# A change to a kernel

A Trainium2 kernel in raw Bass. Each change is traced through the code before it is run; then its result is given, and at the end why.

## The inputs

The reference program's inputs, by name, type and shape:

~~~text
x: float32 [128, 128, 128]
adj: float32 [128, 128, 128]
L0_gnn_W1: float32 [5, 128, 256]
L0_gnn_b1: float32 [5, 256]
L0_gnn_W2: float32 [5, 256, 128]
L0_gnn_b2: float32 [5, 128]
L0_gnn_fusion_w: float32 [5]
L0_ffn_Wr: float32 [128, 8]
L0_ffn_br: float32 [8]
L0_ffn_ln_g: float32 [8, 128]
L0_ffn_ln_b: float32 [8, 128]
L0_ffn_W1: float32 [8, 128, 512]
L0_ffn_b1: float32 [8, 512]
L0_ffn_W2: float32 [8, 512, 128]
L0_ffn_b2: float32 [8, 128]
~~~

## The kernel

This version passes the check below. Parts that the changes do not touch are left out, as marked.

~~~python
from contextlib import ExitStack
import concourse.bass as bass
import numpy as np
from concourse import mybir
ALU = mybir.AluOpType
ACT = mybir.ActivationFunctionType
AX_X = mybir.AxisListType.X
F32 = mybir.dt.float32
F16 = mybir.dt.float16
BF16 = mybir.dt.bfloat16
I32 = mybir.dt.int32
B = N = D = 128
GROUPS = [[(0, 25)], [(0, 9)], [(0, 1), (9, 6)], [(6, 3), (12, 3)], [(3, 3), (9, 3)]]
SIZE = [sum(c for _, c in r) for r in GROUPS]
BATCHES = [4, 8, 16, 16, 16]
OFF = [sum(SIZE[:g]) for g in range(6)]
OFF2 = [sum(s * s for s in SIZE[:g]) for g in range(6)]
NG = SIZE[0]
COLS = OFF[5]
HID = 256
ROWS = [BATCHES[g] * SIZE[g] for g in range(5)]
QUADS = [(g, q) for g in range(5) for q in range(B // BATCHES[g] // 4)]
NQ = len(QUADS)
E, H = 8, 512
HC = H // 128
PAIRS = E * (E - 1) // 2
CH = 32
CHUNKS = [(32, 32), (64, 32), (96, 32), (16, 16), (0, 16)]
NC = len(CHUNKS)
FOURS = [(c, j) for c in range(NC) for j in range(CHUNKS[c][1] // 4)]
FIRST4 = [FOURS.index((c, 0)) for c in range(NC)] + [len(FOURS)]
NORMS_AT = {0: 1, 4: 2, 10: 3}
# ... lines 33 to 38 stand in the diff
REGION = B * N // 128 + 1
DUMMY = PAIRS * REGION
TILES = B * N // 128 + PAIRS
RING = 12
AHEAD = 2
BACK = 2
UNITS = 2 * RING
WRING = 8
BLOCK = 4 * H + D
TABLE = TILES + AHEAD
EPS = 1e-5
S64 = 64.0
S4096 = S64 * S64
NOWHERE = 1 << 20
NEG = -1e30
def build(nc, x, adj, gW1, gb1, gW2, gb2, fusion, Wr, br, ln_g, ln_b, W1, b1, W2, b2, out):
    with ExitStack() as ctx:
        def sb(name, shape, dt=F32):
            return ctx.enter_context(nc.sbuf_tensor(name, shape, dt))
        def sem(name):
            return ctx.enter_context(nc.semaphore(name))
        xg_dram = [nc.dram_tensor(f"xg{g}", [B, SIZE[g] * D], F32).ap() for g in range(5)]
        nt_dram = [nc.dram_tensor(f"nt{g}", [B, SIZE[g] ** 2], F32).ap() for g in range(5)]
        go_dram = [nc.dram_tensor(f"go{g}", [B, SIZE[g] * D], F32).ap() for g in range(5)]
        pay_dram = nc.dram_tensor("pay_rows", [(DUMMY + 1) * 128, ROW], F32).ap()
        out_rows = out.rearrange("b n d -> (b n) d")
        bank = [ctx.enter_context(nc.psum_tensor(f"bank{i}", [128, 512], F32)) for i in range(8)]
        pay = sb("pay", [128, N, ROW])
        slot = sb("slot", [128, N], I32)
        deg = sb("deg", [128, 6, COLS])
# ... lines 69 to 88 left out
        brb = sb("brb", [128, E])
        rev = sb("rev", [128, E])
        logit = sb("logit", [128, CH, E])
        small = sb("small", [128, 16, CH])
        pairs = sb("pairs", [128, PAIRS])
        onehot = sb("onehot", [128, PAIRS * CH], BF16)
        running = sb("running", [128, PAIRS * CH], BF16)
        restart = {n: sb(f"restart{n}", [128, PAIRS * n], BF16) for n in sorted({n for _, n in CHUNKS})}
        rank = sb("rank", [128, PAIRS * CH])
        scratch = rank
        pick = scratch[:, 0:CH * E].rearrange("p (n e) -> p n e", e=E)
        score = scratch[:, CH * E:2 * CH * E].rearrange("p (n e) -> p n e", e=E)
        inpair = scratch[0:PAIRS, 0:TABLE]
        ahead = scratch[0:PAIRS, TABLE:2 * TABLE]
        seen = sb("seen", [128, NC + 1, PAIRS], BF16)
        ones16 = sb("ones16", [128, 128], BF16)
        below = sb("below", [128, 128], BF16)
        ident = sb("ident", [128, 128])
        vrow = sb("vrow", [1, 3, PAIRS])
        one = sb("one", [1, 1])
        tri = sb("tri", [PAIRS, PAIRS])
        tline = sb("tline", [PAIRS, TABLE])
        tcnt = sb("tcnt", [PAIRS, 8])
        tint = sb("tint", [PAIRS, 2], I32)
        experts = sb("experts", [1, TABLE, 2], I32)
        place_of = sb("place_of", [1, TABLE], I32)
        padrow = sb("padrow", [1, 2, PAIRS])
        padint = sb("padint", [1, PAIRS], I32)
        padding = sb("padding", [128, ROW])
        stage = sb("stage", [128, E * H * 2])
        w1f = stage[:, 0:E * H].rearrange("p (e h) -> p e h", e=E)
        w2f = stage[:, E * H:2 * E * H].rearrange("p (e c d) -> p e c d", e=E, c=HC)
        split_w = sb("split_w", [128, E * BLOCK // 2])
        blocks_w = split_w[:, :].bitcast(F16).rearrange("p (e w) -> p e w", e=E)
# ... lines 123 to 129 stand in the diff
        pick64 = last_block[0:E, H + 2 * D:H + 4 * D].rearrange("p (a m) -> p a m", a=2)
        xn = split_w[:, 0:NG * D].rearrange("p (i d) -> p i d", d=D)
        at0 = NG * D
        adjs = split_w[:, at0:at0 + NG * NG]
        at0 += NG * NG
        acomp = split_w[:, at0:at0 + OFF2[5]]
        at0 += OFF2[5]
        nt_sb = split_w[:, at0:at0 + OFF2[5]]
        lng = sb("lng", [128, E])
        lnb = sb("lnb", [128, E])
        g64 = sb("g64", [128, E])
# ... lines 141 to 145 left out
        flat = pay[:, :, :].rearrange("p n r -> p (n r)")
# ... lines 147 to 161 left out
        assert at[0] <= N * ROW
        in_graph = [sem(f"in_graph{k}") for k in range(3)]
        in_adj = sem("in_adj")
        in_gw = sem("in_gw")
        in_chunk = [sem(f"in_chunk{c}") for c in range(NC - 1)]
        in_router = sem("in_router")
        in_experts = sem("in_experts")
        in_b2 = sem("in_b2")
        xg_out = sem("xg_out")
# ... lines 171 to 178 stand in the diff
        pads_out = sem("pads_out")
        consts = sem("consts")
        zeros = sem("zeros")
        vec = sem("vec")
        act_own = sem("act_own")
        norm_ready = sem("norm_ready")
        xn_done = sem("xn_done")
        var_ready = sem("var_ready")
        root_ready = sem("root_ready")
        deg_ready = sem("deg_ready")
        nt_done = sem("nt_done")
        fmax_ready = sem("fmax_ready")
        fexp_ready = sem("fexp_ready")
        bd_ready = sem("bd_ready")
        z_ready = sem("z_ready")
        zs_ready = sem("zs_ready")
        h_ready = sem("h_ready")
        hs_ready = sem("hs_ready")
        s_ready = sem("s_ready")
        ss_ready = sem("ss_ready")
# ... lines 199 to 206 stand in the diff
        yT_ready = sem("yT_ready")
        logits_ready = sem("logits_ready")
        logits_taken = sem("logits_taken")
        gap_ready = sem("gap_ready")
        exp_ready = sem("exp_ready")
        hot_ready = sem("hot_ready")
        rank_ready = sem("rank_ready")
        rank_taken = sem("rank_taken")
# ... lines 215 to 226 stand in the diff
        vcol_ready = sem("vcol_ready")
        member_ready = sem("member_ready")
        trow_ready = sem("trow_ready")
        table_ready = sem("table_ready")
        in_tile = [sem(f"in_tile{i}") for i in range(RING)]
        out_tile = [sem(f"out_tile{i}") for i in range(RING)]
        xin_own = sem("xin_own")
        xin_ready = sem("xin_ready")
        xt_ready = sem("xt_ready")
# ... lines 236 to 246 left out
        def load_values(ap, engine, max_val):
            return nc.values_load_multi_w_load_instructions(
                ap, engines=[engine], min_val=0, max_val=max_val,
                skip_runtime_bounds_check_because="the counts that the entries are computed from bound them")[1]
        def load_one(ap, engine, max_val):
            return load_values(ap, engine, max_val)[0]
        def write_padding(engine, kind, first):
            engine.wait_ge(table_ready, 1)
            for p in range(first, PAIRS, 2):
# ... lines 256 to 261 stand in the diff
            return t[:, OFF2[g]:OFF2[g + 1]].rearrange("p (i j) -> p i j", j=SIZE[g])
        def x_bank(s):
            return bank[s % 2][:, 0:D].bitcast(F16)
        @block.sync
        def _(sp):
            for k, (a, b) in enumerate(((0, 9), (9, 17), (17, NG))):
                sp.dma_start(pay[:, a:b, 0:D], x[:, a:b, :]).then_inc(in_graph[k], 16)
                if a == 0:
                    sp.dma_start(adjs[:, :].rearrange("p (i j) -> p i j", j=NG), adj[:, 0:NG, 0:NG]).then_inc(in_adj, 16)
            c0, n0 = CHUNKS[0]
            sp.dma_start(pay[:, c0:c0 + n0, 0:D], x[:, c0:c0 + n0, :]).then_inc(in_chunk[0], 16)
            sp.wait_ge(wr_zero, 1)
            sp.dma_start(wr[:, 0:E], Wr).then_inc(in_router, 16)
            sp.dma_start(brb[:, :], br.rearrange("(o e) -> o e", o=1).to_broadcast([128, E])).then_inc(in_router, 16)
# ... lines 276 to 282 left out
            def write_group(g):
                to = 0
                for first, count in GROUPS[g]:
                    sp.dma_start(xg_dram[g][:, to * D:(to + count) * D],
                                 xn[:, first:first + count, :].rearrange("p i d -> p (i d)")).then_inc(xg_out, 16)
                    to += count
# ... lines 289 to 291 left out
            def load_pack(i):
                g, q = QUADS[i]
# ... lines 294 to 310 left out
            for c in (1, 2):
                c0, n = CHUNKS[c]
                sp.dma_start(pay[:, c0:c0 + n, 0:D], x[:, c0:c0 + n, :]).then_inc(in_chunk[c], 16)
            sp.dma_start(pay[:, NG:CH, 0:D], x[:, NG:CH, :]).then_inc(in_chunk[3], 16)
            sp.wait_ge(xg_out, 16 * sum(len(r) for r in GROUPS))
            sp.wait_ge(nt_out, 16 * 5)
            done = 0
            for i, (g, q) in enumerate(QUADS):
                p = ROWS[g]
                if i + 2 < NQ:
                    load_pack(i + 2)
                if i == 2:
                    sp.dma_start(w1f, W1.rearrange("e d h -> d e h")).then_inc(in_experts, 16)
                if 3 <= i < 3 + HC:
                    c = i - 3
                    sp.dma_start(w2f[:, :, c, :], W2[:, c * 128:(c + 1) * 128, :].rearrange("e p d -> p e d"))\
                        .then_inc(in_experts, 16)
                if i == 3 + HC:
                    with nc.allow_non_contiguous_dma(reason="small columns of scales and biases"):
                        sp.dma_start(lng[:, :], ln_g.rearrange("e d -> d e")).then_inc(in_experts, 16)
                        sp.dma_start(lnb[:, :], ln_b.rearrange("e d -> d e")).then_inc(in_experts, 16)
                    sp.dma_start(b1f, b1).then_inc(in_experts, 16)
                sp.wait_ge(gpost_ready, i + 1)
# ... lines 334 to 344 stand in the diff
            sp.wait_ge(consts, 1)
            sp.dma_start(pay_dram[DUMMY * 128:(DUMMY + 1) * 128, :], padding[:, :]).then_inc(pads_out, 16)
            write_padding(sp, mybir.EngineType.SP, 0)
            sp.wait_ge(pads_out, 16 * (PAIRS + 1))
            sp.wait_ge(rows_out, 16 * N)
            def load_tile(t, s, round_):
                r = load_one(place_of[0:1, bass.ds(t, 1)], mybir.EngineType.SP, DUMMY)
                r = sp.snap(r * 128)
# ... lines 353 to 365 left out
        def _(pool):
            nc.gpsimd.memset(wr[:, :], 0.0).then_inc(wr_zero, 1)
            nc.gpsimd.memset(padding[:, :], 0.0).then_inc(zeros, 1)
            nc.gpsimd.memset(ones16[:, :], 1.0).then_inc(zeros, 1)
# ... lines 370 to 375 left out
            nc.gpsimd.memset(ones64[:, :], S64).then_inc(zeros, 1)
            nc.gpsimd.memset(pick64, 0.0).then_inc(zeros, 1)
            nc.gpsimd.memset(seen[:, 0, :], 0.0).then_inc(zeros, 1)
# ... lines 379 to 388 left out
            nc.gpsimd.affine_select(out=tri[:, :], in_=tri[:, :], compare_op=ALU.is_ge, fill=0.0, base=0,
                                    pattern=[[1, PAIRS]], channel_multiplier=-1)
# ... lines 391 to 397 left out
            nc.gpsimd.iota(pay[:, :, TOKEN:TOKEN + 1].bitcast(I32), pattern=[[1, N], [0, 1]], base=0, channel_multiplier=N)
            for dst, pattern, base, mult in (
                (rev[:, :], [[-1, E]], E, 0), (pairs[:, :], [[1, PAIRS]], 0, 0),
                (tline[:, :], [[1, TABLE]], 0, 0), (vrow[:, 2, :], [[REGION, PAIRS]], -2 * DUMMY, 0),
                (padrow[:, 0, :], [[REGION * 128, PAIRS]], 0, 0),
# ... lines 403 to 405 left out
            first = 0
            for a in range(E - 1):
                k = E - 1 - a
                nc.gpsimd.memset(vrow[:, 0, first:first + k], float(a))
                nc.gpsimd.iota(vrow[:, 1, first:first + k], pattern=[[1, k]], base=a + 1, channel_multiplier=0,
                               allow_small_or_imprecise_dtypes=True)
                first += k
            nc.gpsimd.memset(one[:, :], 1.0).then_inc(consts, 1)
            pool.wait_ge(in_adj, 16)
            nc.gpsimd.tensor_scalar(adjs[:, 0:NG * NG:NG + 1], adjs[:, 0:NG * NG:NG + 1], 1.0, None, ALU.add)\
                .then_inc(adj_diag, 1)
            pool.wait_ge(adj_diag, 1)
            whole = adjs[:, :].rearrange("p (i j) -> p i j", j=NG)
            for g in range(5):
                row = 0
                for i0, ni in GROUPS[g]:
                    col = 0
                    for j0, nj in GROUPS[g]:
                        last = nc.gpsimd.tensor_copy(square(g)[:, row:row + ni, col:col + nj],
                                                     whole[:, i0:i0 + ni, j0:j0 + nj])
# ... lines 426 to 437 stand in the diff
                pool.sem_inc(row_seen, 1)
                if n is not None:
                    pool.wait_ge(xt_ready, n)
                    pool.sem_inc(row_seen, 1)
                nc.gpsimd.tensor_scalar(xnt[s % 2][:, 1:D], prow[s % RING][:, 1:D], prow[s % RING][:, RSTD:RSTD + 1],
                                        prow[s % RING][:, NBIAS:NBIAS + 1], ALU.mult, ALU.add).then_inc(xin_own, 1)
                own = 2 * t + 1
                pool.wait_ge(xin_own, own)
# ... lines 446 to 448 left out
                nc.gpsimd.tensor_tensor(xsplit[s % 2][:, D:2 * D], xnt[s % 2], xsplit[s % 2][:, 0:D], ALU.subtract)\
# ... lines 450 to 458 left out
            for k in range(2):
                nc.gpsimd.memset(xnt[k][:, 0:1], S64).then_inc(zeros, 1)
# ... lines 461 to 475 left out
        def _(act):
            own = [0]
            def link(ins):
                own[0] += 1
                ins.then_inc(act_own, 1)
                act.wait_ge(act_own, own[0])
# ... lines 482 to 485 left out
            for j in range(NG // 2, NG):
                last = nc.scalar.activation(xn[:, j, :], pay[:, j, 0:D], ACT.Identity, bias=ln[:, 0, 5, j:j + 1],
                                            scale=ln[:, 0, 2, j:j + 1])
# ... lines 489 to 497 left out
            def normalise(k):
# ... lines 499 to 502 left out
                for n in range(4):
                    m = 4 * j + n
                    last = nc.scalar.activation(y[:, k % 2, n, :], pay[:, CHUNKS[c][0] + m, 0:D], ACT.Identity,
                                                bias=ln[:, (c + 1) % 2, 5, m:m + 1], scale=ln[:, (c + 1) % 2, 2, m:m + 1])
                last.then_inc(y_ready, 1)
            def take_yT(k):
# ... lines 509 to 511 left out
                nc.scalar.activation(yT[:, k % 2, :], bank[5 + k % 2][:, :], ACT.Copy).then_inc(yT_ready, 1)
# ... lines 513 to 527 left out
            def quad(i):
                g, q = QUADS[i]
# ... lines 530 to 532 left out
                    act.wait_ge(s_ready, i - 1)
                for c in range(2):
                    last = nc.scalar.activation(hs[:, i % 2, c, 0:p4], bank[1 + c][:, 0:p4], ACT.Relu,
                                                bias=gb1s[:, g, c:c + 1])
                last.then_inc(hs_ready, 1)
                if i >= 1:
                    post(i - 1)
            def post(i):
                g, q = QUADS[i]
# ... lines 542 to 554 stand in the diff
                if i in FOURS_AT:
                    fours(FOURS_AT[i])
                if i in ROUTE_AT:
                    gap_exp(ROUTE_AT[i])
# ... lines 559 to 573 stand in the diff
            def gelu(v, n):
                act.wait_ge(hid_ready, n)
                act.wait_ge(split_ready, n)
                nc.scalar.activation(hid[v % 4], bank[2 + v % 4][:, :], ACT.Gelu, scale=1.0 / S4096).then_inc(gelu_ready, 1)
            def high(v, n):
                act.wait_ge(gelu_ready, n)
                act.wait_ge(e_ready, n)
                nc.scalar.activation(hh[v % 4], hid[v % 4], ACT.Copy, scale=S64).then_inc(high_ready, 1)
            act.sem_inc(gelu_ready, 1)
# ... lines 583 to 600 left out
        def _(pe):
            pe.wait_ge(consts, 1)
            pe.wait_ge(in_router, 32)
            def transposes(k):
# ... lines 605 to 608 left out
                for n in range(4):
                    last = nc.tensor.transpose(bank[5 + k % 2][:, n * 128:(n + 1) * 128], y[:, k % 2, n, :], ident[:, :])
                last.then_inc(yt_ready, 1)
            def logits(k):
                c, j = FOURS[k]
                pe.wait_ge(yT_ready, k + 1)
                if j == 0 and c >= 1:
                    pe.wait_ge(logits_taken, c)
                for n in range(4):
                    col = (4 * j + n) * E
                    last = nc.tensor.matmul(bank[7][:, col:col + LOGW], yT[:, k % 2, n * 128:(n + 1) * 128], wr[:, :],
# ... lines 620 to 626 left out
            def ranks(c):
                pe.wait_ge(hot_ready, c + 1)
                half, n = PAIRS // 2, CHUNKS[c][1]
                for b in range(2):
                    s = slice(b * half, (b + 1) * half)
                    o = bank[5 + b][:, 0:half * n].rearrange("p (a n) -> p a n", n=n)
                    nc.tensor.matmul(o, below[:, :], by_pair(onehot, n)[:, s, :], start=True, stop=False)
                    nc.tensor.matmul(o, ones16[:, :], by_pair(running, n)[:, s, :], start=False, stop=False)
                    last = nc.tensor.matmul(o, ones16[:, :],
                                            seen[:, c, s].rearrange("p (a o) -> p a o", o=1).to_broadcast([128, half, n]),
                                            start=False, stop=True)
                last.then_inc(rank_ready, 1)
            def z(i):
                g, q = QUADS[i]
# ... lines 641 to 644 left out
                for k in range(4):
                    last = nc.tensor.matmul(bank[0][:, k * p:(k + 1) * p], xpack[0:p, i % 2, k, :], bd[0:p, i % 3, k, 0:p],
                                            start=True, stop=True)
                last.then_inc(z_ready, 1)
            def h(i):
                g, q = QUADS[i]
# ... lines 651 to 654 left out
                for c in range(2):
                    last = nc.tensor.matmul(bank[1 + c][:, 0:p4], gw1[:, g, c * 128:(c + 1) * 128], zs[:, i % 2, 0:p4],
                                            start=True, stop=True)
                last.then_inc(h_ready, 1)
            def s_(i):
                g, q = QUADS[i]
# ... lines 661 to 664 left out
                for k in range(4):
                    for c in range(2):
                        last = nc.tensor.matmul(bank[3][0:p, k * D:(k + 1) * D], hs[:, i % 2, c, k * p:(k + 1) * p],
                                                gw2[:, g, c, :], start=(c == 0), stop=(c == 1))
                last.then_inc(s_ready, 1)
            def o(i):
                g, q = QUADS[i]
                p = ROWS[g]
                pe.wait_ge(ss_ready, i + 1)
                if i >= 1:
                    pe.wait_ge(gpre_ready, i)
                for k in range(4):
                    last = nc.tensor.matmul(bank[4][0:p, k * D:(k + 1) * D], bd[0:p, i % 3, k, 0:p], ss[0:p, i % 2, k, :],
                                            start=True, stop=True)
                last.then_inc(o_ready, 1)
# ... lines 680 to 688 stand in the diff
            fours((0, 1))
            fours((2, 3))
            pe.wait_ge(in_gw, 16 * 5)
            z(0)
            for i in range(NQ):
                if i - 1 in ROUTE_AT:
                    ranks(ROUTE_AT[i - 1])
                h(i)
                if i >= 1:
                    o(i - 1)
                if i + 1 < NQ:
                    z(i + 1)
                s_(i)
                if i in FOURS_AT:
# ... lines 703 to 714 stand in the diff
            for k in range(3):
                last = nc.tensor.matmul(bank[3][0:PAIRS, 1 + k:2 + k], vrow[:, k, :], one[:, :], start=True, stop=True)
            last.then_inc(tincl_ready, 1)
            pe.wait_ge(member_ready, 1)
            for k in range(3):
# ... lines 720 to 726 stand in the diff
                for part in range(2):
                    last = nc.tensor.transpose(x_bank(s)[:, part * D:(part + 1) * D],
                                               xsplit[s % 2][:, part * D:(part + 1) * D], ident16[:, :])
                last.then_inc(xt_ready, 1)
            def first_layer(v, n):
                if v % 2 == 0:
                    pe.wait_ge(xT_taken, n)
                pe.wait_ge(w_copied, n)
                w, x2 = wbuf[v % WRING], xT[v // 2 % 2]
                for c in range(HC):
                    o = bank[2 + v % 4][:, c * 128:(c + 1) * 128]
# ... lines 738 to 742 left out
            def second_layer(v, n):
# ... lines 744 to 746 left out
                o = bank[6 + v // 2 % 2][:, v % 2 * D:(v % 2 + 1) * D]
                nc.tensor.matmul(o, ones64[:, :], w[:, 2 * H:2 * H + D], start=True, stop=False)
                for c in range(HC):
# ... lines 750 to 753 left out
                    last = nc.tensor.matmul(o, b, wh, start=False, stop=(c == HC - 1))
# ... lines 755 to 779 left out
        def _(dve):
            own = [0]
            V = nc.vector
            def link(ins):
                own[0] += 1
                ins.then_inc(vec, 1)
                dve.wait_ge(vec, own[0])
            def moments(first, count, r):
                for j in range(count):
                    if first == 0 and count == NG and j in (9, 17):
                        dve.wait_ge(in_graph[j // 8], 16)
                    last = V.bn_stats(stat[:, j, :], pay[:, first + j, 0:D])
                link(last)
                me, mo, qe, qo = (stat[:, 0:count, k] for k in (1, 4, 2, 5))
                V.tensor_tensor(mom[:, 0, 0:count], me, mo, ALU.subtract)
                V.tensor_tensor(mom[:, 1, 0:count], me, mo, ALU.add)
                link(V.tensor_tensor(mom[:, 2, 0:count], qe, qo, ALU.add))
                link(V.scalar_tensor_tensor(out=mom[:, 3, 0:count], in0=mom[:, 0, 0:count], scalar=D / 4.0,
                                            in1=mom[:, 0, 0:count], op0=ALU.mult, op1=ALU.mult))
                link(V.tensor_tensor(mom[:, 4, 0:count], mom[:, 2, 0:count], mom[:, 3, 0:count], ALU.add))
# ... lines 800 to 807 left out
            for j in range(NG // 2):
                last = V.tensor_scalar(xn[:, j, :], pay[:, j, 0:D], ln[:, 0, 2, j:j + 1], ln[:, 0, 5, j:j + 1],
                                       ALU.mult, ALU.add)
# ... lines 811 to 814 left out
            for g in range(5):
                last = V.tensor_reduce(deg[:, 0, OFF[g]:OFF[g + 1]], square(g), AX_X, ALU.add)
            link(last)
            link(V.tensor_scalar(deg[:, 1, :], deg[:, 0, :], 0.0, None, ALU.is_equal))
            V.tensor_tensor(deg[:, 2, :], deg[:, 0, :], deg[:, 1, :], ALU.add).then_inc(deg_ready, 1)
            link(V.tensor_scalar(deg[:, 4, :], deg[:, 1, :], -1.0, 1.0, ALU.mult, ALU.add))
# ... lines 821 to 823 left out
            for g in range(5):
                s = SIZE[g]
                inv = deg[:, 3, OFF[g]:OFF[g + 1]].rearrange("p (o n) -> p o n", o=1).to_broadcast([128, s, s])
                last = V.tensor_tensor(square(g, nt_sb), square(g).rearrange("p n m -> p m n"), inv, ALU.mult)
            link(last)
            for g in range(5):
                s = SIZE[g]
                inv = deg[:, 3, OFF[g]:OFF[g + 1]].rearrange("p (m o) -> p m o", o=1).to_broadcast([128, s, s])
                last = V.tensor_tensor(square(g, nt_sb), square(g, nt_sb), inv, ALU.mult)
            last.then_inc(nt_done, 1)
            def norms(c):
                first, count = CHUNKS[c]
                r = (c + 1) % 2
# ... lines 837 to 843 stand in the diff
                dve.wait_ge(root_ready, 3 + 2 * c)
                m = slice(0, count)
                link(V.reciprocal(ln[:, r, 2, m], ln[:, r, 1, m]))
                link(V.tensor_tensor(mom[:, 2, m], ln[:, r, 0, m], ln[:, r, 2, m], ALU.mult))
                V.tensor_tensor(ln[:, r, 3, m], mom[:, 2, m], ln[:, r, 2, m], ALU.mult).then_inc(var_ready, 1)
                V.tensor_scalar(mom[:, 3, m], mom[:, 1, m], -0.5, None, ALU.mult)
                link(V.scalar_tensor_tensor(out=ln[:, r, 5, m], in0=mom[:, 1, m], scalar=-0.5, in1=ln[:, r, 2, m],
                                            op0=ALU.mult, op1=ALU.mult))
                row = pay[:, first:first + count, :]
                dve.wait_ge(root_ready, 4 + 2 * c)
                link(V.reciprocal(mom[:, 4, m], ln[:, r, 4, m]))
                link(V.scalar_tensor_tensor(out=row[:, :, RSTD], in0=mom[:, 4, m], scalar=S64, in1=ln[:, r, 2, m],
                                            op0=ALU.mult, op1=ALU.mult))
                V.tensor_tensor(row[:, :, NBIAS], mom[:, 3, m], row[:, :, RSTD], ALU.mult).then_inc(ln_ready, 1)
            def over(v):
                return v.rearrange("p (n o) -> p n o", o=1).to_broadcast([128, v.shape[1], E])
            def route(c):
                dve.wait_ge(logits_ready, FIRST4[c + 1])
                first, count = CHUNKS[c]
                m = slice(0, count)
                revb = rev[:, :].rearrange("p (o e) -> p o e", o=1).to_broadcast([128, count, E])
                brbb = brb[:, :].rearrange("p (o e) -> p o e", o=1).to_broadcast([128, count, E])
                V.tensor_tensor(logit[:, m, :], bank[7][:, 0:count * E].rearrange("p (n e) -> p n e", e=E), brbb, ALU.add)\
                    .then_inc(logits_taken, 1)
                dve.wait_ge(logits_taken, c + 1)
                for k in range(2):
# ... lines 870 to 873 left out
                    if k == 0:
                        link(V.tensor_tensor(pick[:, m, :], revb, over(small[:, 2, m]), ALU.is_equal))
                        link(V.scalar_tensor_tensor(out=logit[:, m, :], in0=pick[:, m, :], scalar=NEG,
                                                    in1=logit[:, m, :], op0=ALU.mult, op1=ALU.add))
                V.tensor_tensor(small[:, 5, m], small[:, 1, m], small[:, 0, m], ALU.subtract).then_inc(gap_ready, 1)
# ... lines 879 to 881 left out
                V.tensor_scalar(small[:, 10, m], small[:, 7, m], -0.5, E / 2.0, ALU.mult, ALU.add)
                link(V.tensor_tensor(small[:, 11, m], small[:, 7, m], small[:, 8, m], ALU.subtract))
                link(V.scalar_tensor_tensor(out=small[:, 12, m], in0=small[:, 7, m], scalar=E - 1.0,
                                            in1=small[:, 10, m], op0=ALU.add, op1=ALU.mult))
                link(V.scalar_tensor_tensor(out=small[:, 13, m], in0=small[:, 12, m], scalar=-1.0,
                                            in1=small[:, 11, m], op0=ALU.add, op1=ALU.add))
                link(V.tensor_tensor(
                    by_pair(onehot, count), small[:, 13, m].rearrange("p (o n) -> p o n", o=1).to_broadcast([128, PAIRS, count]),
                    pairs[:, :].rearrange("p (a o) -> p a o", o=1).to_broadcast([128, PAIRS, count]), ALU.is_equal))
                flat_size = PAIRS * count
                link(V.tensor_tensor_scan(running[:, 0:flat_size], restart[count][:, :], onehot[:, 0:flat_size], 0.0,
                                          ALU.mult, ALU.add))
                V.tensor_tensor(seen[:, c + 1, :], seen[:, c, :], by_pair(running, count)[:, :, count - 1], ALU.add).then_inc(seen_ready, 1)
                V.tensor_scalar(small[:, 14, m], small[:, 13, m], float(REGION * 128), None, ALU.mult).then_inc(hot_ready, 1)
                dve.wait_ge(exp_ready, c + 1)
                link(V.tensor_scalar(small[:, 10, m], small[:, 6, m], 1.0, S4096, ALU.add, ALU.mult))
                link(V.reciprocal(small[:, 11, m], small[:, 10, m]))
                link(V.tensor_tensor(small[:, 12, m], small[:, 6, m], small[:, 11, m], ALU.mult))
                link(V.tensor_tensor(small[:, 10, m], small[:, 11, m], small[:, 12, m], ALU.subtract))
                link(V.tensor_tensor(small[:, 15, m], small[:, 10, m], small[:, 9, m], ALU.mult))
                row = pay[:, first:first + count, :]
                V.tensor_tensor(row[:, :, WA], small[:, 12, m], small[:, 15, m], ALU.add)
                V.tensor_tensor(row[:, :, WB], small[:, 11, m], small[:, 15, m], ALU.subtract)
            def place(c):
                dve.wait_ge(rank_ready, c + 1)
                half = PAIRS // 2
                first, count = CHUNKS[c]
                m = slice(0, count)
                for b in range(2):
                    s = slice(b * half, (b + 1) * half)
                    last = V.tensor_tensor(by_pair(rank, count)[:, s, :], bank[5 + b][:, 0:half * count].rearrange("p (a n) -> p a n", n=count),
                                           by_pair(onehot, count)[:, s, :], ALU.mult)
                last.then_inc(rank_taken, 1)
                dve.wait_ge(rank_taken, c + 1)
                link(V.tensor_reduce(small[:, 12, m], by_pair(rank, count).rearrange("p a n -> p n a"), AX_X, ALU.add))
# ... lines 917 to 932 stand in the diff
            link(V.reciprocal(fstat[:, 2:3], fstat[:, 1:2]))
            link(V.tensor_scalar(fus[:, :], fus[:, :], fstat[:, 2:3], None, ALU.mult))
            link(V.tensor_tensor(wb2[:, :, :], wb2[:, :, :],
                                 fus[:, :].rearrange("p (g o) -> p g o", o=1).to_broadcast([128, 5, D]), ALU.mult))
            def blocks(i):
                g, q = QUADS[i]
                p, s, n = ROWS[g], SIZE[g], BATCHES[g]
                dve.wait_ge(in_pack[i % 2], 32 * (i // 2 + 1))
# ... lines 941 to 948 left out
            def take_z(i):
                p4 = 4 * ROWS[QUADS[i][0]]
# ... lines 951 to 953 left out
                V.tensor_copy(zs[:, i % 2, 0:p4], bank[0][:, 0:p4]).then_inc(zs_ready, 1)
            def take_s(i):
                p = ROWS[QUADS[i][0]]
# ... lines 957 to 959 left out
                V.tensor_copy(ss[0:p, i % 2, :, :], bank[3][0:p, :].rearrange("p (k d) -> p k d", d=D)).then_inc(ss_ready, 1)
            def take_o(i):
                g = QUADS[i][0]
                p = ROWS[g]
                dve.wait_ge(o_ready, i + 1)
                if i >= 2:
                    dve.wait_ge(go_out[i % 2], 16 * (i // 2))
                V.scalar_tensor_tensor(
                    out=gpost[0:p, i % 2, :, :], in0=bank[4][0:p, :].rearrange("p (k d) -> p k d", d=D),
                    scalar=fus[0:p, g:g + 1],
                    in1=wb2[0:p, g, :].rearrange("p (o d) -> p o d", o=1).to_broadcast([p, 4, D]),
                    op0=ALU.mult, op1=ALU.add).then_inc(gpre_ready, 1)
            def mix_for(e):
                if e == 0:
                    dve.wait_ge(in_experts, 16 * (1 + HC + 3))
                    link(V.tensor_scalar(g64[:, :], lng[:, :], S64, None, ALU.mult))
                elif e >= 2:
                    dve.wait_ge(w1_ready, e - 1)
                V.tensor_scalar(pick64[:, e % 2, 0:1], ident[0:E, e:e + 1], S64, None, ALU.mult)
# ... lines 979 to 989 stand in the diff
            for i in range(NQ):
                if i >= 1 and i + 1 < NQ:
                    blocks(i + 1)
                if i >= 1:
                    take_o(i - 1)
                if i + 1 < NQ:
                    take_z(i + 1)
# ... lines 997 to 1017 stand in the diff
            link(V.tensor_copy(tcnt[:, 2:3], bank[3][0:PAIRS, 0:1]))
            link(V.tensor_tensor(tcnt[:, 3:4], tcnt[:, 2:3], tcnt[:, 1:2], ALU.subtract))
            V.tensor_copy(tcnt[:, 4:6], bank[3][0:PAIRS, 1:3])
            V.tensor_tensor(tcnt[:, 6:7], bank[3][0:PAIRS, 3:4], tcnt[:, 3:4], ALU.subtract)
            V.tensor_scalar(ahead[:, :], tline[:, :], tcnt[:, 3:4], None, ALU.is_ge)
            link(V.tensor_scalar(inpair[:, :], tline[:, :], tcnt[:, 2:3], None, ALU.is_ge))
            V.tensor_tensor(inpair[:, :], ahead[:, :], inpair[:, :], ALU.subtract).then_inc(member_ready, 1)
            dve.wait_ge(trow_ready, 1)
            V.tensor_copy(experts[:, :, :].rearrange("p t k -> p k t"),
                          bank[4][0:1, 0:2 * TABLE].rearrange("p (k t) -> p k t", k=2))
            link(V.scalar_tensor_tensor(out=ahead[0:1, :], in0=bank[4][0:1, 2 * TABLE:3 * TABLE], scalar=2.0 * DUMMY,
# ... lines 1029 to 1040 stand in the diff
            V.tensor_scalar(b2s[0:1, :, :], by_e(b2f[0:1, :]), S64, None, ALU.mult)
            link(V.tensor_scalar(b2hi[32:33, 0:E * D], b2f[32:33, :], S64, None, ALU.mult))
            V.scalar_tensor_tensor(out=b2s[32:33, :, :], in0=by_e(b2f[32:33, :]), scalar=S64, in1=by_e(b2hi[32:33, 0:E * D]),
                                   op0=ALU.mult, op1=ALU.subtract).then_inc(b2_done, 1)
            def copy_weights(t, s):
                pair = load_values(experts[0:1, bass.ds(t, 1), :].rearrange("p t k -> p (t k)"), mybir.EngineType.DVE, E - 1)
                for k in range(2):
                    V.tensor_copy(wbuf[(2 * s + k) % WRING], blocks_w[:, bass.ds(pair[k], 1), :].rearrange("p e w -> p (e w)"))\
                        .then_inc(w_copied, 1)
            def low(v, n):
                dve.wait_ge(high_ready, n)
                V.scalar_tensor_tensor(out=hl[v % 4], in0=hid[v % 4], scalar=S64, in1=hh[v % 4], op0=ALU.mult,
                                       op1=ALU.subtract).then_inc(split_ready, 1)
            def combine(t, s):
                r, b = prow[s % RING], bank[6 + s % 2]
                V.scalar_tensor_tensor(out=orow[s % RING], in0=b[:, 0:D], scalar=r[:, WA:WA + 1], in1=r[:, 0:D],
                                       op0=ALU.mult, op1=ALU.add).then_inc(half_ready, 1)
                dve.wait_ge(half_ready, t + 1)
                V.scalar_tensor_tensor(out=orow[s % RING], in0=b[:, D:2 * D], scalar=r[:, WB:WB + 1], in1=orow[s % RING],
                                       op0=ALU.mult, op1=ALU.add).then_inc(row_ready, 2)
            dve.sem_inc(split_ready, 4)
# ... lines 1062 to 1068 stand in the diff
                dve.wait_ge(e_ready, u + 1)
                if u % 2 == 0:
                    copy_weights(t + 1, t + 1)
                    if t >= 3:
                        combine(t - 3, t - 3)
                if u >= 2:
                    low(u - 2, u + 1)
            with dve.Fori(1, TILES // RING) as i:
                for v in range(UNITS):
# ... lines 1078 to 1108 left out
~~~

## The check

Each version is built for the chip and then run in the instruction-level simulator with its race detector on. The run must end, and the outputs must be finite and agree with the reference within bounds. A version can fail by a data race, a semaphore race, a deadlock, NaN or inf, wrong values, a read of memory that it has not written, or a refusal by the build. The simulator fills memory that was never written with NaN and refuses most reads of bytes that still belong to an earlier tile.

## Change 1, to the kernel above

~~~diff
--- before.py
+++ after.py
@@ -33,6 +33,9 @@
 FOURS_AT = {0: (4, 5), 1: (6, 7), 3: (8, 9), 4: (10, 11), 5: (12, 13), 6: (14, 15),
             7: (16, 17), 8: (18, 19), 9: (20, 21), 10: (22, 23), 12: (24, 25), 13: (26, 27)}
 ROUTE_AT = {2: 0, 7: 1, 11: 2, 14: 3}
+SECOND_AT = 10
+FIRST_AT = 15
+EARLY = NQ - FIRST_AT
 LOGW = 96
 MEAN, NBIAS, RSTD, WA, WB, TOKEN = 0, 128, 129, 130, 131, 132
 ROW = 133
@@ -123,7 +126,6 @@
         w1s = blocks_w[:, :, 0:2 * H].rearrange("p e (t h) -> p e t h", t=2)
         w2s = blocks_w[:, :, 2 * H:4 * H].rearrange("p e (c t d) -> p e c t d", c=HC, t=2)
         b2s = blocks_w[:, :, 4 * H:BLOCK]
-        gl = split_w[:, 0:COLS * D].rearrange("p (i d) -> p i d", d=D)
         last_block = split_w[:, (E - 1) * BLOCK // 2:E * BLOCK // 2]
         b1f = last_block[0:E, 0:H]
         mix = last_block[:, H:H + 2 * D].rearrange("p (a m) -> p a m", a=2)
@@ -171,8 +173,7 @@
         nt_out = sem("nt_out")
         in_pack = [sem(f"in_pack{i}") for i in range(2)]
         go_out = [sem(f"go_out{i}") for i in range(2)]
-        group_out = sem("group_out")
-        in_gl = [sem(f"in_gl{g}") for g in range(5)]
+        summed = sem("summed")
         adj_diag = sem("adj_diag")
         adj_copied = sem("adj_copied")
         wr_zero = sem("wr_zero")
@@ -199,8 +200,6 @@
         o_ready = sem("o_ready")
         gpre_ready = sem("gpre_ready")
         gpost_ready = sem("gpost_ready")
-        gl_added = sem("gl_added")
-        gl_early = sem("gl_early")
         ln_ready = sem("ln_ready")
         y_ready = sem("y_ready")
         yt_ready = sem("yt_ready")
@@ -215,12 +214,14 @@
         slots_ready = sem("slots_ready")
         rows_out = sem("rows_out")
         seen_ready = sem("seen_ready")
-        w_high = sem("w_high")
+        w1_high = sem("w1_high")
+        w2_high = sem("w2_high")
         b2_done = sem("b2_done")
         b2_cleared = sem("b2_cleared")
         mix_ready = sem("mix_ready")
         w1_ready = sem("w1_ready")
-        w_low = sem("w_low")
+        w1_low = sem("w1_low")
+        w2_low = sem("w2_low")
         cnt_ready = sem("cnt_ready")
         ntile_ready = sem("ntile_ready")
         tincl_ready = sem("tincl_ready")
@@ -256,6 +257,8 @@
                 r = load_one(padint[0:1, p:p + 1], kind, DUMMY * 128 - 128)
                 engine.dma_start(pay_dram[bass.ds(r, 128), :], padding[:, :]).then_inc(pads_out, 16)
         block = ctx.enter_context(nc.Block())
+        def w_bank(e):
+            return bank[7] if e < EARLY else bank[e % 2]
         def by_pair(t, count):
             return t[:, 0:PAIRS * count].rearrange("p (a n) -> p a n", n=count)
         def square(g, t=acomp):
@@ -334,11 +337,6 @@
                 rows = go_dram[g].rearrange("b (i d) -> (b i) d", d=D)[q * 4 * p:(q + 1) * 4 * p, :]
                 sp.dma_start(rows.rearrange("(k p) d -> p k d", k=4), gpost[0:p, i % 2, :, :])\
                     .then_inc(go_out[i % 2], 16)
-                if i + 1 == NQ or QUADS[i + 1][0] > g:
-                    for k in range(2):
-                        sp.wait_ge(go_out[k], 16 * ((i + 2 - k) // 2))
-                    sp.dma_start(gl[:, OFF[g]:OFF[g + 1], :].rearrange("p i d -> p (i d)"), go_dram[g])\
-                        .then_inc(in_gl[g], 16)
             sp.wait_ge(o_ready, NQ)
             for r in (0, 32):
                 sp.dma_start(b2f[r:r + 1, :], b2.rearrange("(o e) d -> o (e d)", o=1)).then_inc(in_b2, 16)
@@ -426,12 +424,38 @@
                         col += nj
                     row += ni
             last.then_inc(adj_copied, 1)
-            for c, (first, count) in enumerate(CHUNKS):
-                pool.wait_ge(slots_ready, c + 1)
+            def scatter_nodes(first, count):
                 for n in range(first, first + count):
                     nc.gpsimd.indirect_dma_start(
                         out=pay_dram, out_offset=bass.IndirectOffsetOnAxis(ap=slot[:, n:n + 1], axis=0),
                         in_=pay[:, n, :], in_offset=None).then_inc(rows_out, 16)
+            def sum_group(g):
+                last = max(i for i in range(NQ) if QUADS[i][0] == g)
+                for k in range(2):
+                    pool.wait_ge(go_out[k], 16 * ((last + 2 - k) // 2))
+                if g >= 1:
+                    pool.wait_ge(summed, 16 * sum(len(r) for r in GROUPS[:g]))
+                to = 0
+                for first, count in GROUPS[g]:
+                    pool.dma_start(pay[:, first:first + count, 0:D],
+                                   go_dram[g].rearrange("b (i d) -> b i d", d=D)[:, to:to + count, :],
+                                   accum_op=ALU.add).then_inc(summed, 16)
+                    to += count
+            for c in range(3):
+                if c == 2:
+                    sum_group(0)
+                pool.wait_ge(slots_ready, c + 1)
+                scatter_nodes(*CHUNKS[c])
+            sum_group(1)
+            pool.wait_ge(slots_ready, 4)
+            first, count = CHUNKS[3]
+            scatter_nodes(first, count // 2)
+            sum_group(2)
+            scatter_nodes(first + count // 2, count // 2)
+            sum_group(3)
+            sum_group(4)
+            pool.wait_ge(slots_ready, 5)
+            scatter_nodes(*CHUNKS[4])
             last_token = pool.to_reg(B * N - 1)
             def prepare(t, s, i, n):
                 pool.wait_ge(in_tile[s % RING], 16 * (i + 1 + s // RING))
@@ -542,13 +566,11 @@
                 p = ROWS[g]
                 act.wait_ge(gpre_ready, i + 1)
                 nc.scalar.activation(gpost[0:p, i % 2, :, :], gpost[0:p, i % 2, :, :], ACT.Relu).then_inc(gpost_ready, 1)
-            def expert_high(e):
-                if e == 0:
-                    act.wait_ge(in_experts, 16 * (1 + HC + 3))
-                    act.wait_ge(gl_added, 1)
+            def high1(e):
                 act.wait_ge(w1_ready, e + 1)
-                nc.scalar.activation(w1s[:, e, 0, :], bank[7][:, :], ACT.Copy)
-                nc.scalar.activation(w2s[:, e, :, 0, :], w2f[:, e, :, :], ACT.Copy, scale=S64).then_inc(w_high, 1)
+                nc.scalar.activation(w1s[:, e, 0, :], w_bank(e)[:, :], ACT.Copy).then_inc(w1_high, 1)
+            def high2(e):
+                nc.scalar.activation(w2s[:, e, :, 0, :], w2f[:, e, :, :], ACT.Copy, scale=S64).then_inc(w2_high, 1)
             act.wait_ge(in_gw, 16 * 5)
             for i in range(NQ):
                 quad(i)
@@ -559,15 +581,24 @@
                 if i in NORMS_AT:
                     root1(NORMS_AT[i])
                     root2(NORMS_AT[i])
+                if i >= SECOND_AT and i < SECOND_AT + E - 1:
+                    if i == SECOND_AT:
+                        act.wait_ge(in_experts, 16 * (1 + HC + 3))
+                    high2(i - SECOND_AT)
+                if i >= FIRST_AT:
+                    high1(i - FIRST_AT)
             post(NQ - 1)
+            for e in range(EARLY, EARLY + 3):
+                high1(e)
             root1(NC - 1)
             root2(NC - 1)
             for k in range(FIRST4[NC - 1], FIRST4[NC], 2):
                 fours((k, k + 1))
             gap_exp(NC - 1)
+            for e in range(EARLY + 3, E):
+                high1(e)
+            high2(E - 1)
             write_padding(act, mybir.EngineType.Activation, 1)
-            for e in range(E):
-                expert_high(e)
             def take_x(s, n):
                 act.wait_ge(xt_ready, n)
                 nc.scalar.activation(xT[s % 2], x_bank(s), ACT.Copy).then_inc(xT_taken, 2)
@@ -680,9 +711,11 @@
             def mix_first(e):
                 if e == 0:
                     pe.wait_ge(in_experts, 16 * (1 + HC + 3))
-                    pe.wait_ge(logits_taken, NC)
-                else:
-                    pe.wait_ge(w_low, 2 * e - 1)
+                    pe.wait_ge(logits_taken, NC - 1)
+                elif e < EARLY:
+                    pe.wait_ge(w1_low, e)
+                elif e >= EARLY + 2:
+                    pe.wait_ge(w1_low, e - 1)
                 pe.wait_ge(mix_ready, e + 1)
                 nc.tensor.matmul(bank[7][:, :], mix[:, e % 2, :], w1f[:, e, :], start=True, stop=False)
                 nc.tensor.matmul(bank[7][:, :], pick64[:, e % 2, :], b1f, start=False, stop=True).then_inc(w1_ready, 1)
@@ -703,12 +736,17 @@
                     if i - 1 in ROUTE_AT:
                         pe.wait_ge(rank_taken, ROUTE_AT[i - 1] + 1)
                     fours(FOURS_AT[i])
+                if i >= FIRST_AT:
+                    mix_first(i - FIRST_AT)
             o(NQ - 1)
+            for e in range(EARLY, EARLY + 3):
+                mix_first(e)
+            pe.wait_ge(w1_low, EARLY)
             for k in range(FIRST4[NC - 1], FIRST4[NC], 2):
                 fours((k, k + 1))
             ranks(NC - 1)
             pe.wait_ge(seen_ready, NC)
-            nc.tensor.matmul(bank[1][0:PAIRS, 0:1], seen[:, NC, :], ones16[:, 0:1], start=True, stop=True)
+            nc.tensor.matmul(bank[7][0:PAIRS, 0:1], seen[:, NC, :], ones16[:, 0:1], start=True, stop=True)
             nc.tensor.matmul(bank[2][0:1, 0:PAIRS], ones16[:, 0:1], seen[:, NC, :], start=True, stop=True).then_inc(cnt_ready, 1)
             pe.wait_ge(ntile_ready, 1)
             nc.tensor.matmul(bank[3][0:PAIRS, 0:1], tri[:, :], tcnt[:, 1:2], start=True, stop=True)
@@ -720,7 +758,7 @@
                 last = nc.tensor.matmul(bank[4][0:1, k * TABLE:(k + 1) * TABLE], tcnt[:, 4 + k:5 + k], inpair[:, :],
                                         start=True, stop=True)
             last.then_inc(trow_ready, 1)
-            for e in range(E):
+            for e in range(EARLY + 3, E):
                 mix_first(e)
             def turn(s, n):
                 pe.wait_ge(xin_ready, n)
@@ -837,7 +875,7 @@
                 if c < NC - 1:
                     dve.wait_ge(in_chunk[c], 16)
                 if c >= 3:
-                    dve.wait_ge(gl_early if c == 3 else gl_added, 1)
+                    dve.wait_ge(summed, 16 * sum(len(r) for r in (GROUPS if c == NC - 1 else GROUPS[:1])))
                 if c >= 2:
                     dve.wait_ge(y_ready, FIRST4[c - 1])
                 moments(first, count, r)
@@ -917,16 +955,6 @@
                 V.tensor_tensor(slot[:, first:first + count], small[:, 12, m], small[:, 14, m], ALU.add)\
                     .then_inc(slots_ready, 1)
             norms(0)
-            def add_group(g):
-                dve.wait_ge(in_gl[g], 16)
-                if g >= 1:
-                    dve.wait_ge(gl_early, g)
-                col = OFF[g]
-                for first, count in GROUPS[g]:
-                    v = pay[:, first:first + count, 0:D]
-                    last = V.tensor_tensor(v, v, gl[:, col:col + count, :], ALU.add)
-                    col += count
-                last.then_inc(gl_early if g < 4 else gl_added, 1)
             dve.wait_ge(in_gw, 16 * 5)
             V.tensor_reduce(fstat[:, 0:1], fus[:, :], AX_X, ALU.max, negate=True).then_inc(fmax_ready, 1)
             dve.wait_ge(fexp_ready, 1)
@@ -979,11 +1007,13 @@
                 link(V.tensor_scalar(mix[:, e % 2, :], ident[:, :], g64[:, e:e + 1], None, ALU.mult))
                 link(V.tensor_scalar(mix[0:1, e % 2, :], ones64[0:1, :], lng[0:1, e:e + 1], -1.0, ALU.mult, ALU.mult))
                 V.tensor_scalar(mix[:, e % 2, 0:1], lnb[:, e:e + 1], S64, None, ALU.mult).then_inc(mix_ready, 1)
-            def expert_low(e):
-                dve.wait_ge(w_high, e + 1)
-                V.tensor_tensor(w1s[:, e, 1, :], bank[7][:, :], w1s[:, e, 0, :], ALU.subtract).then_inc(w_low, 1)
+            def low1(e):
+                dve.wait_ge(w1_high, e + 1)
+                V.tensor_tensor(w1s[:, e, 1, :], w_bank(e)[:, :], w1s[:, e, 0, :], ALU.subtract).then_inc(w1_low, 1)
+            def low2(e):
+                dve.wait_ge(w2_high, e + 1)
                 V.scalar_tensor_tensor(out=w2s[:, e, :, 1, :], in0=w2f[:, e, :, :], scalar=S64,
-                                       in1=w2s[:, e, :, 0, :], op0=ALU.mult, op1=ALU.subtract).then_inc(w_low, 1)
+                                       in1=w2s[:, e, :, 0, :], op0=ALU.mult, op1=ALU.subtract).then_inc(w2_low, 1)
             blocks(0)
             blocks(1)
             take_z(0)
@@ -997,21 +1027,25 @@
                 take_s(i)
                 if i - 1 in ROUTE_AT:
                     place(ROUTE_AT[i - 1])
-                if i == 10:
-                    add_group(0)
                 if i in NORMS_AT:
                     norms(NORMS_AT[i])
                 if i in ROUTE_AT:
                     route(ROUTE_AT[i])
+                if SECOND_AT <= i < SECOND_AT + E - 1:
+                    low2(i - SECOND_AT)
+                if i >= FIRST_AT:
+                    mix_for(i - FIRST_AT)
+                    low1(i - FIRST_AT)
             take_o(NQ - 1)
-            for g in range(1, 5):
-                add_group(g)
+            for e in range(EARLY, EARLY + 3):
+                mix_for(e)
+                low1(e)
             norms(NC - 1)
             route(NC - 1)
             place(NC - 1)
             dve.wait_ge(cnt_ready, 1)
             V.tensor_tensor(padint[:, :], bank[2][0:1, 0:PAIRS], padrow[:, 0, :], ALU.add)
-            link(V.tensor_scalar(tint[:, 0:1], bank[1][0:PAIRS, 0:1], 127.0, None, ALU.add))
+            link(V.tensor_scalar(tint[:, 0:1], bank[7][0:PAIRS, 0:1], 127.0, None, ALU.add))
             link(V.tensor_scalar(tint[:, 1:2], tint[:, 0:1], 7, None, ALU.arith_shift_right))
             V.tensor_copy(tcnt[:, 1:2], tint[:, 1:2]).then_inc(ntile_ready, 1)
             dve.wait_ge(tincl_ready, 1)
@@ -1029,12 +1063,11 @@
                                         in1=tline[0:1, :], op0=ALU.add, op1=ALU.add))
             V.tensor_scalar(place_of[:, :], ahead[0:1, :], float(DUMMY), None, ALU.min).then_inc(table_ready, 1)
             V.memset(b2s[:, :, :], 0.0).then_inc(b2_cleared, 1)
-            mix_for(0)
-            mix_for(1)
-            for e in range(E):
-                expert_low(e)
-                if e + 2 < E:
-                    mix_for(e + 2)
+            for e in range(EARLY + 3, E):
+                mix_for(e)
+            for e in range(EARLY + 3, E):
+                low1(e)
+            low2(E - 1)
             dve.wait_ge(in_b2, 32)
             dve.wait_ge(b2_cleared, 1)
             by_e = (lambda v: v.rearrange("p (e d) -> p e d", e=E))
@@ -1062,7 +1095,8 @@
             dve.wait_ge(rows_out, 16 * N)
             dve.wait_ge(table_ready, 1)
             dve.wait_ge(b2_done, 1)
-            dve.wait_ge(w_low, 2 * E)
+            dve.wait_ge(w1_low, E)
+            dve.wait_ge(w2_low, E)
             copy_weights(0, 0)
             for u in range(UNITS):
                 t = u // 2
~~~

### Trace

**Step 1. The diff, hunk by hunk.**
- Constants: SECOND_AT=10, FIRST_AT=15, EARLY=NQ-15.
- `gl`, `group_out` and `in_gl` go; `summed` comes.
- `gl_added` and `gl_early` go.
- `w_high`/`w_low` split into `w1_high`, `w2_high`, `w1_low`, `w2_low`.
- `w_bank(e)`: bank 7 for e < EARLY, else bank e%2.
- SP: the reload of `go_dram` goes.
- Pool: scatters are interleaved with accumulating DMAs into `pay`, semaphore `summed`.
- ACT: `expert_high` is split into `high1` and `high2`, spread over the quads and the tail.
- PE: `mix_first` gets new waits and is spread out; the count matmul moves from bank 1 to bank 7.
- DVE: `norms` waits on `summed`; `add_group` goes; `expert_low` is split; the tint read moves to bank 7; the final waits are renamed.

**Step 2. Sizes.** B//BATCHES//4 gives 8, 4, 2, 2, 2, so NQ=18 and EARLY=3. Quads 0-7 are g0, 8-11 g1, 12-13 g2, 14-15 g3, 16-17 g4. ROWS = 100, 72, 112, 96, 96. FIRST4 = 0, 8, 16, 24, 28, 32.

**Step 3. Do the waits on `go_out` cover the group sums?** For g=0, last=7: k=0 waits 16*(9//2)=64, k=1 waits 16*(8//2)=64, four stores each. Could quad 8's store fill the count early? It follows `take_o(8)`, which has `dve.wait_ge(go_out[i % 2], 16 * (i // 2))` = 64. For last=17 the waits are 144 and 144, nine stores each. The counts are exact.

**Step 4. `summed`.** Piece counts are 1, 1, 2, 2, 2. `sum_group(1)` waits 16, (2) 32, (3) 64, (4) 96, and the total is 128. `norms(3)` waits 16 and `norms(4)` waits 128. No later group's increment can fill an earlier wait, since each group starts after the full earlier total. Pieces within a group name disjoint nodes, so no two accumulates in flight share bytes. The Trainium skill says accumulate needs the GpSimd queue and a wait for the earlier access of the same bytes; both hold, and both sides are F32.

**Step 5. Do scatters read rows being summed?** Chunks 0-2 are nodes 32-127. Chunk 3 is 16-31, touched only by group 0, which `norms(3)` waited for. Groups 1-4 touch nodes 0-14, all in chunk 4, scattered after slots_ready 5, hence after `norms(4)` saw 128. Disjoint.

**Step 6. Deadlock in the new order?** Pool reaches `sum_group(0)` after slots_ready 2, given by `place(1)` in trip 8; quad 7's output also comes in trip 8. `norms(3)` is in trip 10. `sum_group(1)` needs quads to 11 and slots 3 (trip 12). Slots 4 come in trip 15. The last sums need quad 17, whose `post(17)` precedes high1(3) on ACT, while `take_o(17)` precedes `mix_for(3)` on DVE. Nothing circular.
The expert chain: trip 15 has `mix_for(0)`, `mix_first(0)`, `high1(0)`, `low1(0)`; `logits_taken` 4 arrived in trip 14. Trip 16: PE waits w1_low 1. Tail: `mix_for(3)` waits w1_ready 2. `mix_first(5)` waits w1_low 4, (6) 5, (7) 6. Each is reachable.

**Step 7. Overlays in `split_w`.** xn, adjs, acomp and nt_sb end at 3200+625+827+827=5479 floats; the last block starts at 7616. `high2(0)` overwrites block 0 in trip 10 after `in_experts` 128, whose loads SP issued after waiting for `xg_out` and `nt_out`. Block 7 holds b1f, mix and pick64: `high2(6)` stays in block 6, and `high1(7)` and `high2(7)` follow w1_ready 8. No overwrite.

**Step 8. Does the writer use the bank that the readers use?** `mix_first` still reads `nc.tensor.matmul(bank[7][:, :], mix[:, e % 2, :], w1f[:, e, :], ...)` and likewise for b1f; those are context lines with bank 7 literal. The readers are `w_bank(e)[:, :]` in `high1` and `low1`. For e=0, 1, 2 that is bank 7: they agree. For e=3 it is bank 1, e=4 bank 0, e=5 bank 1, e=6 bank 0, e=7 bank 1. PE never puts expert weights there. So `high1(3)` copies bank 1, the left-over of `h(17)`, into `w1s[:, 3, 0, :]`.

**Step 9. What is in bank 1, all 512 columns?** `h(i)` writes `bank[1 + c][:, 0:p4]`, with p4 = 400, 288, 448, 384, 384. The largest is 448. The old count matmul wrote only column 0 of bank 1 and now writes bank 7. In the printed code nothing else writes bank 1 before the tile loop's x_bank. Columns 448-511 are thus never written. Bank 0 gets `z` with 4*p, also at most 448 columns. No left-out line is quoted as writing there.
`high1(3)` reads `bank[1][:, :]`, columns 448-511 included: in the simulator these are NaN. `low1(3)` reads the same columns and subtracts. Both halves of expert 3's first-layer weights hold NaN in 64 hidden columns, which go through `copy_weights`, `first_layer`, Gelu and `second_layer` into the outputs of tokens using expert 3.

**Step 10. Does a race come sooner?** `mix_first(3)` writes bank 7 with no w1_low wait, while `low1(2)` read it. It waits mix_ready 4, incremented by DVE after `low1(2)` in a strict FIFO queue, so it is ordered. `mix_first(4)` overwrites bank 7, which has no reader of expert 3. `high1(3)` on bank 1 comes after w1_ready 4, after `h(17)` on PE. Logits of the last chunk follow `pe.wait_ge(w1_low, EARLY)`. The bank 7 count read by DVE precedes ntile_ready. No collision before `high1(3)`.
Later, `turn(0)` writes bank 0 and `turn(1)` bank 1, while `low1(6)` and `low1(7)` read those banks. The printed wait in `turn` is only `xin_ready`, and SP's chain goes through table_ready, rows_out and pads_out. ACT issues its padding DMAs after `high1(7)`, but that does not cover `low1(7)`. Lines before the PE loop are left out, so this stays open; in time it comes after `high1(3)`.

**Step 11. Forecast.** The fault met first, on every schedule, is the bank mismatch: experts 3-7 take their first layer from banks 0 and 1 instead of bank 7. Were every column written, it would give wrong values; as 64 columns of each bank were never written, NaN should appear at `high1(3)`. This could also be reported as a read of unwritten memory. Wrong values rank next, then the possible bank race of `turn` with `low1`.

Verdict before the run: it produces NaN or inf (chance of passing: 2 in 100).

### Result

The version read memory that it had not written, or went out of bounds.

~~~text
RuntimeError: Attempt to read data for psum tensor bank1 (id: 2) accessed memory that's partially uninitialized
~~~

## Trying a fix

Steps 8 and 9 found it: the message's bank1 is what `high1(3)` reads through `w_bank(3)`, whose columns 448 to 511 nobody wrote. `mix_first` must write `w_bank(e)`. Step 10's open end needs PE to wait for `low1(7)` before `turn`.

~~~diff
--- before.py
+++ after.py
@@ -718,6 +718,6 @@
                     pe.wait_ge(w1_low, e - 1)
                 pe.wait_ge(mix_ready, e + 1)
-                nc.tensor.matmul(bank[7][:, :], mix[:, e % 2, :], w1f[:, e, :], start=True, stop=False)
-                nc.tensor.matmul(bank[7][:, :], pick64[:, e % 2, :], b1f, start=False, stop=True).then_inc(w1_ready, 1)
+                nc.tensor.matmul(w_bank(e)[:, :], mix[:, e % 2, :], w1f[:, e, :], start=True, stop=False)
+                nc.tensor.matmul(w_bank(e)[:, :], pick64[:, e % 2, :], b1f, start=False, stop=True).then_inc(w1_ready, 1)
             fours((0, 1))
             fours((2, 3))
@@ -761,4 +761,5 @@
             for e in range(EARLY + 3, E):
                 mix_first(e)
+            pe.wait_ge(w1_low, E)
             def turn(s, n):
                 pe.wait_ge(xin_ready, n)
~~~

Both matmuls now fill all 512 columns of the bank that `high1` and `low1` read. The waits fit: expert 5 waits for `low1(3)`, 6 for `low1(4)`, 7 for `low1(5)`, each the last reader of its bank. The added wait for 8 depends only on work issued before it, so it closes no circle. The risk is a second fault hidden so far, in the accumulates into `pay` or in left-out lines; passing is likely. Chance of passing: 86 in 100.

The patched version passed the check.

The run confirms that `mix_first` writing through `w_bank(e)` removes the refused read; the patched version was not run on a chip. It cures the fault. The text above the patch says that step 10's open end "needs" PE to wait for `low1(7)` before `turn`; that is a guess at left-out lines, which may already order the two.

## Why change 1 failed

The deciding rule comes from the message: the simulator refuses a read of PSUM that includes unwritten bytes, before any value is judged. In the kernel before the change, the writer and both readers named `bank[7]` literally, and its matmuls filled all 512 columns.

A chip would be harmed (not run): by the code, experts 3 to 7 would take stale `h` or `z` results from banks 1 and 0 as first-layer weights.

The trace in hindsight. The trace found the cause, but the form of failure that it put first was not what the check reported. Step 8 decided it, and step 9 counted the 448 written columns correctly. The course of the NaN through both halves of the weights into the outputs, and step 11's "NaN should appear at `high1(3)`", are false: the read itself was refused, the alternative that step 11 named only in passing.

Step 10's doubt, `turn` writing banks 0 and 1 against `low1(6)` and `low1(7)`, rested on left-out lines. The failing run stopped before it could show such a race, and the patched version waits for `w1_low` of 8 there, so neither run settles whether the printed order was enough. Step 9's claim that nothing else writes bank 1 also leaned on unseen lines; the message agrees with it.

To carry over. When a change makes a buffer's bank depend on an index through a helper such as `w_bank(e)`, check that the writer uses it as well as every reader, at an index on each side of its condition. Where they differ, compare the bytes read with all that earlier writes to that bank have covered: an unwritten remainder makes the simulator refuse the read before any value is judged, and a bank that is fully written, with no bytes that still belong to an earlier tile, still hands the reader stale values.
